# A change to a kernel

A Trainium2 kernel in raw Bass. Each change is traced through the code before it is run; then its result is given, and at the end why.

## The inputs

From the reference program:

~~~python
kernel_name = 'mk_seq_preln_d2_jaxref_r4_fa5cc8'
~~~

The reference program's inputs, by name, type and shape:

~~~text
L0_attn_hidden_states: float32 [16, 512, 256]
L0_attn_w_q: float32 [256, 256]
L0_attn_w_k: float32 [256, 256]
L0_attn_w_v: float32 [256, 256]
L0_attn_w_o: float32 [256, 256]
L0_ffn_fast_b: float32 [16, 16]
L0_ffn_w_fc: float32 [1024, 256]
L0_ffn_w_proj: float32 [256, 1024]
L0_ffn_u: float32 [1024, 16]
L0_ffn_v: float32 [16, 256]
L0_ffn_gate: float32 []
L1_attn_qkv_w: float32 [768, 256]
L1_attn_qkv_b: float32 [768]
L1_attn_out_w: float32 [256, 256]
L1_attn_out_b: float32 [256]
L1_ffn_W_in: float32 [2040, 256]
L1_ffn_b_in: float32 [2040]
L1_ffn_W_out: float32 [256, 2040]
~~~

## The kernel

This version passes the check below. Parts that the changes do not touch are left out, as marked.

~~~python
import concourse.bass as bass
from concourse import mybir
from contextlib import ExitStack
import numpy as np
F32 = mybir.dt.float32
F16 = mybir.dt.float16
ACT = mybir.ActivationFunctionType
ALU = mybir.AluOpType
AX = mybir.AxisListType
P = 128
B, S, D = 16, 512, 256
T = S // P
KD = D // P
H = 16
HD = D // H
HH = P // HD
G = 4
NG = H // G
QSCALE = HD ** -0.5
BLK = 256
F0 = 1024
M0 = F0 // P
PAR, DEPTH = 8, 7
NODES = 2 ** (DEPTH + 1) - 1
INNER = 2 ** DEPTH - 1
LEAVES = NODES - INNER
EPS = 1e-5
RANK = 16
HI, LO = 0, 1
QPART = [HI, HI, LO]
KPART = [HI, LO, HI]
SLOTS = len(QPART)
WS = 64.0
HALF = 64
MROW = SLOTS * HD
NMR = 3 * (S // BLK)
KROWS = MROW + NMR
PAIR = 2
PAIRS = B // PAIR
PHASES = 8
ATT = {0: 0, 1: 1, 4: 2, 5: 3}
NATT = len(ATT)
UNITS = PAIR * M0
TREES = PAIR * PAR
LEAD = 7
ROWS = G * NMR
def build(nc, t, out):
    ctx = ExitStack()
    with ctx:
        def sb(name, shape, dt=F32):
            return ctx.enter_context(nc.sbuf_tensor(name, shape, dt))
        def sem(name):
            return ctx.enter_context(nc.semaphore(name))
# ... lines 54 to 108 left out
        def halves(q):
            return x[q][:].rearrange("p (a b) d -> p a (b d)", a=2)
# ... lines 111 to 120 left out
        ps = ctx.enter_context(nc.psum_tensor("ps", [P, 8, S], F32))
# ... lines 122 to 135 left out
        x_in = [sem(f"x_in{q}") for q in range(PAIR)]
# ... lines 137 to 151 left out
        stack = [sem("stack0"), sem("stack1")]
# ... lines 153 to 157 left out
        mstack = [sem("mstack0"), sem("mstack1")]
# ... lines 159 to 200 left out
        ALL_IN = 16 * (len(loads) - PAIR)
# ... lines 202 to 208 left out
        TERN = 18
        NORM = {0: 0, 1: 1, 2: 2, 4: 3, 3: 4, 5: 5, 6: 6, 7: 7}
        DONE = {0: 0, 2: 1, 1: 2, 3: 3, 4: 4, 5: 5, 6: 6, 7: 7}
        T_BANK = {0: (7, 6), 1: (6, 7), 2: (1, 7), 3: (6, 7), 4: (0, 1), 5: (6, 7), 6: (1, 7), 7: (7, 6)}
        Q_BANK = {0: (6, 7, 6, 7), 1: (7, 7, 7, 7), 4: (0, 1, 6, 7), 5: (7, 7, 7, 7)}
        V_BANK = {0: (6, 7), 1: (7, 7), 4: (0, 1), 5: (7, 7)}
        N_BANK = {0: (7, 7, 7, 7), 1: (7, 0, 1, 7), 4: (7, 7, 7, 7), 5: (7, 6, 7, 6)}
        A_BANK = {0: (7, 0), 1: (0, 1), 4: (7, 0), 5: (7, 6)}
        P_BANK = {0: (1, 0), 1: (7, 6), 4: (1, 0), 5: (7, 6)}
        FFN = {2: 0, 3: 1, 6: 2, 7: 3}
        NFFN = len(FFN)
# ... lines 220 to 224 left out
        def sel_at(a, leaf):
            return bank[leaf if a < TREES - 4 else 6 + leaf]
        @block.sync
        def _(sp):
            for dst, src in loads[:-PAIR]:
                sp.dma_start(dst, src).then_inc(w_in, 16)
            for q in range(PAIR):
                sp.dma_start(*loads[len(loads) - PAIR + q]).then_inc(y_out[q], 16)
            def load(q, wrap):
                sp.dma_start(x[q][:], t["x"][bass.ds(wrap * PAIR + q, 1)].rearrange("o (t p) d -> p (o t) d", p=P)).then_inc(x_in[q], 16)
            load(0, 0)
            load(1, 0)
            sp.wait_ge(w_lo, len(w_parts))
            for half in range(2):
                sp.dma_start(kst[half * HALF + MROW:half * HALF + KROWS].rearrange("p q a s -> p (q a) s"),
                             t["krows"].bitcast(F16).rearrange("r (a s) -> r a s", a=H)).then_inc(krows_in, 16)
            def stack_up(n, ai, c):
                hf, (dst, slots) = c // 2, ((qst, QPART), (kst, KPART))[c % 2]
                for part in (HI, LO):
                    sp.wait_ge((qk_hi, qk_lo)[part], n * 4 + (c + 1))
                    for s in range(SLOTS):
                        if slots[s] == part:
                            for half in range(2):
                                sp.dma_start(dst[half * HALF + s * HD:half * HALF + (s + 1) * HD, ai % 2, hf * G:(hf + 1) * G, :],
                                             parts[half * HALF:(half + 1) * HALF, part, c, :]).then_inc(stack[hf], 16)
            def rows_up(n, ai, g):
                sp.wait_ge(mrow_sb, n * NG + (g + 1))
                for half in range(2):
                    sp.dma_start(qst[half * HALF + MROW:half * HALF + KROWS, ai % 2, 2 * g:2 * g + 2, :],
                                 nrow[half * (ROWS // 2):(half + 1) * (ROWS // 2), g % 2, :]).then_inc(mstack[g % 2], 16)
            def send(b, q):
                sp.wait_ge(x_upd, (b * PHASES + 6 + q) * 2 + 2)
                sp.dma_start(out[bass.ds(b * PAIR + q, 1)].rearrange("o (t p) d -> p (o t) d", p=P),
                             xs[q].rearrange("p a (b d) -> p (a b) d", b=2)).then_inc(y_out[q], 16)
            def replace(b, q):
                sp.wait_ge(ln_h, b * (PHASES * T) + (7 + q) * T)
                sp.dma_start(xs[q], halves(q)).then_inc(x_kept[q], 16)
                sp.wait_ge(x_kept[q], b * 16 + 16)
                load(q, (b + 1) % PAIRS)
            for c in range(4):
                stack_up(0, 0, c)
            rows_up(0, 0, 0)
            with sp.Fori(0, PAIRS) as b:
                for ai in range(NATT):
                    n = b * NATT + ai
                    if ai % 2 == 0:
                        rows_up(n, ai, 1)
                        stack_up(n + 1, ai + 1, 0)
                        stack_up(n + 1, ai + 1, 1)
                        rows_up(n, ai, 2)
                        rows_up(n, ai, 3)
                        stack_up(n + 1, ai + 1, 2)
                        stack_up(n + 1, ai + 1, 3)
                        rows_up(n + 1, ai + 1, 0)
                    else:
                        for g in range(1, NG):
                            rows_up(n, ai, g)
                    if ai == 1:
                        for c in range(4):
                            stack_up(n + 1, ai + 1, c)
                        rows_up(n + 1, ai + 1, 0)
                sp.wait_ge(pv_step, b * (NATT * H) + NATT * H)
                replace(b, 0)
                replace(b, 1)
                n4 = (b + 1) * NATT
                stack_up(n4, 0, 0)
                stack_up(n4, 0, 1)
                send(b, 0)
                stack_up(n4, 0, 2)
                stack_up(n4, 0, 3)
                rows_up(n4, 0, 0)
                send(b, 1)
            for q in range(PAIR):
                sp.wait_ge(y_out[q], 16 * PAIRS + 16)
            for q in range(PAIR):
                sp.wait_ge(x_in[q], 16 * (PAIRS + 1))
                sp.wait_ge(stack[q], (16 * 4 * SLOTS) * (PAIRS * NATT + 1))
            sp.wait_ge(mstack[0], 64 * PAIRS * NATT + 32)
        @block.gpsimd
        def _(pool):
            nc.gpsimd.memset(mhalf[:], -0.5).then_inc(pool_set, 1)
            nc.gpsimd.memset(zero[:], 0.0).then_inc(pool_set, 1)
            pool.wait_ge(pool_set, 2)
            pool.wait_ge(w_in, ALL_IN)
            def rstd_of(b, ph):
                pool.wait_ge(ln_mv, (b * PHASES + NORM[ph]) * 7 + 7)
                nc.gpsimd.tensor_tensor(rstd[:], vpe[:], mhalf[:], ALU.pow).then_inc(ln_rstd, 1)
            def qk_low(n, c):
                pool.wait_ge(qk_sb, n * 4 + (c + 1))
                nc.gpsimd.tensor_tensor(parts[:, LO, c, :], qk[:, c % 2, :], parts[:, HI, c, :], ALU.subtract).then_inc(qk_lo, 1)
            def split_maxima(n, l, g):
                u, k = g % 2, n * (4 * NG) + 4 * g
                pool.wait_ge(max_rd, n * (H * T) + (g + 1) * (G * T))
                a = nmax[:, u] if l == 0 else nmax[:, u, :, 0:1, :].to_broadcast([P, T * 2, 2, 2])
                nc.gpsimd.tensor_tensor(np_[:, u, :, 0], a, zero[:].to_broadcast([P, T * 2, 2, 2]), ALU.add).then_inc(msplit, 1)
                pool.wait_ge(msplit, k + 1)
                nc.gpsimd.tensor_tensor(nres[:, u], a, np_[:, u, :, 0], ALU.subtract).then_inc(msplit, 1)
                pool.wait_ge(msplit, k + 2)
                nc.gpsimd.tensor_tensor(np_[:, u, :, 1], nres[:, u], zero[:].to_broadcast([P, T * 2, 2, 2]), ALU.add).then_inc(msplit, 1)
                pool.wait_ge(msplit, k + 3)
                nc.gpsimd.tensor_tensor(np_[:, u, :, 2], nres[:, u], np_[:, u, :, 1], ALU.subtract).then_inc(msplit, 1)
            def add_bias(b, q):
                pool.wait_ge(ln_h, b * (PHASES * T) + (NORM[4 + q] + 1) * T)
                nc.gpsimd.tensor_tensor(x[q][:], x[q][:], bo[:].rearrange("p (o d) -> p o d", o=1).to_broadcast([P, T, D]),
                                        ALU.add).then_inc(xb_done, 1)
            def square(b, c):
                pool.wait_ge(relu_rd, b * UNITS + (c + 1))
                nc.gpsimd.tensor_tensor(r2[:, c % 4, :], rr[:, c % 4, :], rr[:, c % 4, :], ALU.mult).then_inc(sq, 1)
            def square_low(b, c):
                pool.wait_ge(sq_hi, b * UNITS + (c + 1))
                nc.gpsimd.tensor_tensor(rlo[:, c % M0, :], r2[:, c % 4, :], rhi[:, c % M0, :], ALU.subtract).then_inc(sq_lo, 1)
            def ffn_residual(b, q):
                for half in range(2):
                    pool.wait_ge(scl_mul, (b * PAIR + q) * 2 + (half + 1))
                    nc.gpsimd.tensor_tensor(halves(q)[:, half, :], scaled[:, half, :], halves(q)[:, half, :], ALU.add).then_inc(x_upd, 1)
            def attention_even(b, ph):
                n, l = b * NATT + ATT[ph], ph // 4
                if l:
                    rstd_of(b, 5)
                split_maxima(n, l, 1)
                qk_low(n + 1, 0)
                split_maxima(n, l, 2)
                qk_low(n + 1, 1)
                split_maxima(n, l, 3)
                if l:
                    add_bias(b, 0)
                qk_low(n + 1, 2)
                split_maxima(n + 1, l, 0)
                qk_low(n + 1, 3)
            def attention_odd(b, ph):
                n, l = b * NATT + ATT[ph], ph // 4
                split_maxima(n, l, 1)
                split_maxima(n, l, 2)
                split_maxima(n, l, 3)
                if l:
                    add_bias(b, 1)
                rstd_of(b, ph + 1)
            def leaf_low(b, a):
                for leaf, rows in ((0, INNER), (1, LEAVES)):
                    pool.wait_ge(mhi_sb, b * (2 * TREES) + (2 * a + leaf + 1))
                    nc.gpsimd.tensor_tensor(mlo[0:rows, a % 2, leaf, :], masked[0:rows, a % 2, leaf, :],
                                            mhi[0:rows, a % 2, leaf, :], ALU.subtract).then_inc(mlo_sb, 1)
            rstd_of(0, 0)
            for c in range(4):
                qk_low(0, c)
            split_maxima(0, 0, 0)
            rstd_of(0, 1)
            with pool.Fori(0, PAIRS) as b:
                attention_even(b, 0)
                attention_odd(b, 1)
                for c in range(M0):
                    square(b, c)
                ffn_residual(b, 0)
                rstd_of(b, 4)
                rstd_of(b, 3)
                n2 = b * NATT + 2
                for c in range(4):
                    qk_low(n2, c)
                square(b, 8)
                square(b, 9)
# ... lines 385 to 387 left out
                    square_low(b, c - 1)
                split_maxima(n2, 1, 0)
                square(b, 15)
                square_low(b, 14)
                square_low(b, 15)
                ffn_residual(b, 1)
                attention_even(b, 4)
                attention_odd(b, 5)
                n4 = (b + 1) * NATT
                for a in range(TREES):
                    if a == 5:
                        rstd_of(b, 7)
                    if a == 6:
                        rstd_of(b + 1, 0)
                    if a == 9:
                        qk_low(n4, 0)
                        qk_low(n4, 1)
                    if a == 10:
                        rstd_of(b + 1, 1)
                    if a == 11:
                        qk_low(n4, 2)
                        qk_low(n4, 3)
                    leaf_low(b, a)
                    if a == 14:
                        split_maxima(n4, 0, 0)
        @block.scalar
        def _(act):
            act.wait_ge(w_in, ALL_IN)
            nc.scalar.activation(wabs, raw_fc.rearrange("p k n -> p (k n)"), ACT.Abs).then_inc(abs_done, 1)
            act.wait_ge(mean_ps, 2)
            nc.scalar.activation(wabs, raw_pr.rearrange("p k n -> p (k n)"), ACT.Abs).then_inc(abs_done, 1)
            act.wait_ge(g1_ps, 2)
            nc.scalar.activation(g1, ps[0:RANK, 4:6, :].rearrange("p a s -> p (a s)"), ACT.Copy).then_inc(g1_sb, 1)
            for i, (raw, hi, lo) in enumerate(w_parts):
                if i == len(w_parts) - 1:
                    act.wait_ge(tern, TERN)
                nc.scalar.activation(hi, raw, ACT.Copy, scale=WS).then_inc(w_hi, 1)
            def hT_high(b, ph, k):
                act.wait_ge(hT_ps, (b * PHASES + NORM[ph]) * KD + (k + 1))
                nc.scalar.activation(hT[ph % 2][:, HI, k, :], bank[T_BANK[ph][k]], ACT.Copy).then_inc(hT_hi, 1)
            def qk_read(n, ph, c):
                l = ph // 4
                act.wait_ge(qk_ps, n * 4 + (c + 1))
                scale = (1.0 if c % 2 else QSCALE) / WS
                bias = bqk[:, c:c + 1] if l else 0.0
                src = bank[Q_BANK[ph][c]]
                nc.scalar.activation(parts[:, HI, c, :], src, ACT.Identity, scale=scale, bias=bias).then_inc(qk_hi, 1)
                if c >= 2:
                    act.wait_ge(qk_lo, n * 4 + (c - 1))
                nc.scalar.activation(qk[:, c % 2, :], src, ACT.Identity, scale=scale, bias=bias).then_inc(qk_sb, 1)
            def values(n, ph, j):
                act.wait_ge(v_ps, n * 2 + (j + 1))
                nc.scalar.activation(vn[:, ph % 2, 2 * j:2 * j + 2, :, 0:HD].rearrange("p t a d -> p (t a) d"),
                                     bank[V_BANK[ph][j]].rearrange("p (a d) -> p a d", d=HD), ACT.Copy, scale=1.0 / WS).then_inc(v_sb, 1)
            def row_read(n, g):
                act.wait_ge(mrow_ps, n * NG + (g + 1))
                if g >= 2:
                    act.wait_ge(mstack[g % 2], n * (2 * 32) + 32 * (g // 2))
                nc.scalar.activation(nrow[:, g % 2, :], row_bank[:, 0:S], ACT.Copy).then_inc(mrow_sb, 1)
            def out_read(n, ph, g):
                act.wait_ge(pv_step, n * H + (g + 1) * T)
                nc.scalar.activation(oT[:, group_at(ph, g), :], bank[6], ACT.Copy).then_inc(oT_sb, 1)
            def attn_high(n, ph, k):
                act.wait_ge(aT_ps, n * KD + (k + 1))
                nc.scalar.activation(hT[ph % 2][:, HI, k, :], bank[A_BANK[ph][k]], ACT.Copy).then_inc(aT_hi, 1)
            def exps(b, ph, s, hf):
                n, g = b * NATT + ATT[ph], s // G
                act.wait_ge(exp_ps, n * (2 * H) + (2 * s + hf + 1))
                if ph == 0 and s == 4 and hf == 1:
                    for q in range(PAIR):
                        act.wait_ge(y_out[q], b * 16 + 16)
                nc.scalar.activation(probs[:, g % 2, 2 * hf:2 * hf + 2, s % G, :],
                                     ps[:, 2 + 2 * hf:4 + 2 * hf, :], ACT.Exp).then_inc(exp_rd, 1)
            def attention_even(b, ph):
                n, nxt = b * NATT + ATT[ph], ph + 1
                for s in range(H):
                    exps(b, ph, s, 0)
                    if s % G == 3 and s > 3:
                        out_read(n, ph, s // G - 1)
                    exps(b, ph, s, 1)
                    if s % G == 1:
                        row_read(*((n, (s + 3) // G) if s < 13 else (n + 1, 0)))
                    if s in (1, 2):
                        hT_high(b, nxt, s - 1)
                    if s in (3, 4):
                        qk_read(n + 1, nxt, s - 3)
                    if s in (7, 8) and nxt < 4:
                        values(n + 1, nxt, s - 7)
                    if s in (11, 12):
                        qk_read(n + 1, nxt, s - 9)
            def attention_odd(b, ph):
                n, nxt = b * NATT + ATT[ph], ph + 1
                for s in range(H):
                    exps(b, ph, s, 0)
                    if s == 3:
                        out_read(n - 1, ph - 1, NG - 1)
                    if s % G == 3 and s > 3:
                        out_read(n, ph, s // G - 1)
                    exps(b, ph, s, 1)
                    if s % G == 1 and s < 13:
                        row_read(n, (s + 3) // G)
                    if s in (8, 9):
                        attn_high(n - 1, ph - 1, s - 8)
                    if s == 14:
                        hT_high(b, nxt, 0)
                        hT_high(b, nxt, 1)
            def relu(b, c):
                act.wait_ge(fc_ps, b * UNITS + (c + 1))
                if c >= 4:
                    act.wait_ge(sq, b * UNITS + (c - 3))
                nc.scalar.activation(rr[:, c % 4, :], bank[2 + c % 2], ACT.Relu, scale=1.0 / WS).then_inc(relu_rd, 1)
            def square_high(b, c):
                act.wait_ge(sq, b * UNITS + (c + 1))
                nc.scalar.activation(rhi[:, c % M0, :], r2[:, c % 4, :], ACT.Copy).then_inc(sq_hi, 1)
            hT_high(0, 0, 0)
            hT_high(0, 0, 1)
            qk_read(0, 0, 0)
            qk_read(0, 0, 1)
            values(0, 0, 0)
            values(0, 0, 1)
            qk_read(0, 0, 2)
            qk_read(0, 0, 3)
            row_read(0, 0)
            with act.Fori(0, PAIRS) as b:
                attention_even(b, 0)
                attention_odd(b, 1)
                n1 = b * NATT + 1
                relu(b, 0)
                relu(b, 1)
                square_high(b, 0)
                relu(b, 2)
                square_high(b, 1)
                out_read(n1, 1, NG - 1)
                for c in range(3, M0):
                    relu(b, c)
                    square_high(b, c - 1)
                square_high(b, M0 - 1)
                attn_high(n1, 1, 0)
                attn_high(n1, 1, 1)
                n2 = b * NATT + 2
                hT_high(b, 4, 0)
                hT_high(b, 4, 1)
# ... lines 530 to 541 left out
                square_high(b, 15)
                row_read(n2, 0)
                attention_even(b, 4)
                attention_odd(b, 5)
                n3, n4 = b * NATT + 3, (b + 1) * NATT
                for a in range(TREES):
                    for leaf, rows in ((1, LEAVES), (0, INNER)):
                        if leaf:
                            act.wait_ge(lg_ps, b * (2 * TREES) + (2 * a + 2))
                            if a >= 2:
                                act.wait_ge(masked_sb, b * (2 * TREES) + 2 * (a - 1))
                        else:
                            act.wait_ge(dec_sb, b * TREES + (a + 1))
                        nc.scalar.activation(actv[0:rows, a % 2, leaf, :], bank[2 + leaf][0:rows], ACT.Silu, scale=1.0 / WS,
                                             bias=bin_[0:rows, a % PAR, leaf:leaf + 1]).then_inc(lg_act, 1)
                    if a == 1:
                        out_read(n3, 5, NG - 1)
                    if a == 3:
                        attn_high(n3, 5, 0)
                        attn_high(n3, 5, 1)
                    if a == 6:
                        hT_high(b, 7, 0)
                        hT_high(b, 7, 1)
                    if a == 8:
                        hT_high(b + 1, 0, 0)
                        hT_high(b + 1, 0, 1)
                    if a == 9:
                        qk_read(n4, 0, 0)
                        qk_read(n4, 0, 1)
                    if a == 10:
                        values(n4, 0, 0)
                        values(n4, 0, 1)
                    if a == 11:
                        qk_read(n4, 0, 2)
                        qk_read(n4, 0, 3)
                    for leaf, rows in ((0, INNER), (1, LEAVES)):
                        act.wait_ge(masked_sb, b * (2 * TREES) + (2 * a + leaf + 1))
                        nc.scalar.activation(mhi[0:rows, a % 2, leaf, :], masked[0:rows, a % 2, leaf, :], ACT.Copy).then_inc(mhi_sb, 1)
                row_read(n4, 0)
        @block.vector
        def _(dve):
            dve.wait_ge(w_in, ALL_IN)
            nc.vector.memset(onesf, 1.0 / D).then_inc(ones_set, 1)
            nc.vector.memset(onesp, 1.0 / F0).then_inc(ones_set, 1)
            nc.vector.tensor_scalar_mul(bqk[:, 0:4:2], bqk[:, 0:4:2], QSCALE).then_inc(ones_set, 1)
            nc.vector.tensor_scalar_mul(binw[:], bin_[:], WS).then_inc(ones_set, 1)
            v3 = lambda a, k, w: a[:, 0:k * w].rearrange("p (k n) -> p k n", k=k)
            bc = lambda a, k, w: a[:, 0:w].rearrange("p (o n) -> p o n", o=1).to_broadcast([P, k, w])
            dve.wait_ge(mean_ps, 2)
            nc.vector.tensor_scalar_max(scl, ps[:, 0:2, :].rearrange("p a s -> p (a s)"), 1e-5).then_inc(tern, 1)
            dve.wait_ge(tern, 1)
# ... lines 593 to 629 left out
            def arrived(b, q):
                dve.wait_ge(x_in[q], b * 16 + 16)
                for tt in range(T):
                    stats_of(q, tt)
            def moments(b, ph):
                m = b * PHASES + NORM[ph]
                even, odd = stats[:, :, 0:3], stats[:, :, 3:6]
                dve.wait_ge(ln_stats, m * T + T)
                nc.vector.tensor_tensor(mean[:], even[:, :, 1], odd[:, :, 1], ALU.add).then_inc(ln_mv, 1)
                nc.vector.tensor_tensor(dif[:], even[:, :, 1], odd[:, :, 1], ALU.subtract).then_inc(ln_mv, 1)
                nc.vector.tensor_tensor(vpe[:], even[:, :, 2], odd[:, :, 2], ALU.add).then_inc(ln_mv, 1)
                dve.wait_ge(ln_mv, m * 7 + 3)
                nc.vector.tensor_scalar(mean[:], mean[:], 0.5, None, ALU.mult).then_inc(ln_mv, 1)
                nc.vector.tensor_tensor(dif[:], dif[:], dif[:], ALU.mult).then_inc(ln_mv, 1)
                nc.vector.tensor_scalar(vpe[:], vpe[:], 1.0 / D, EPS, ALU.mult, ALU.add).then_inc(ln_mv, 1)
                dve.wait_ge(ln_mv, m * 7 + 6)
                nc.vector.scalar_tensor_tensor(vpe[:], dif[:], 0.25, vpe[:], ALU.mult, ALU.add).then_inc(ln_mv, 1)
            def normalise(b, ph):
                dve.wait_ge(ln_rstd, b * PHASES + (NORM[ph] + 1))
                for tt in range(T):
                    nc.vector.tensor_scalar(h[:, tt, :], x[ph % 2][:, tt, :], mean[:, tt:tt + 1], rstd[:, tt:tt + 1],
                                            ALU.subtract, ALU.mult).then_inc(ln_h, 1)
            def hT_low(b, ph, k):
                dve.wait_ge(hT_hi, (b * PHASES + NORM[ph]) * KD + (k + 1))
                nc.vector.tensor_tensor(hT[ph % 2][:, LO, k, :], bank[T_BANK[ph][k]], hT[ph % 2][:, HI, k, :], ALU.subtract).then_inc(hT_lo, 1)
            def values(n, ph, j):
                dve.wait_ge(v_ps, n * 2 + (j + 1))
                nc.vector.scalar_tensor_tensor(
                    vn[:, ph % 2, 2 * j:2 * j + 2, :, 0:HD],
                    bank[V_BANK[ph][j]].rearrange("p (t a d) -> p t a d", t=2, d=HD), 1.0 / WS,
                    bv[:].rearrange("p (o a d) -> p o a d", o=1, d=HD).to_broadcast([P, 2, H, HD]), ALU.mult, ALU.add).then_inc(v_sb, 1)
# ... lines 661 to 681 left out
            def attn_residual(b, ph, half):
                q = ph % 2
                dve.wait_ge(proj_ps, (b * NATT + ATT[ph]) * 2 + (half + 1))
                if ph // 4 == 1:
                    dve.wait_ge(xb_done, b * PAIR + (q + 1))
# ... lines 687 to 697 left out
            def tree_residual(b, q):
                dve.wait_ge(x_kept[q], b * 16 + 16)
                for half in range(2):
                    dve.wait_ge(acc_ps, (b * NFFN + 2 + q) * 2 + (half + 1))
                    nc.vector.scalar_tensor_tensor(xs[q][:, half, :], bank[4 + half], 1.0 / WS, xs[q][:, half, :],
                                                   ALU.mult, ALU.add).then_inc(x_upd, 1)
# ... lines 704 to 706 left out
            def attention_even(b, ph):
                n, l, nxt = b * NATT + ATT[ph], ph // 4, ph + 1
                for s in range(H):
                    ahead = (n, l, s + LEAD) if s + LEAD < H else (n + 1, l, s + LEAD - H)
                    maxima(*ahead, (0, 1))
                    if s == 0 and l:
                        stats_after(b, 3, 0)
                        stats_after(b, 3, 1)
                    if s == 1 and l:
                        normalise(b, 5)
                    if s in (2, 3):
                        hT_low(b, nxt, s - 2)
                    if s in (8, 9) and l:
                        values(n + 1, nxt, s - 8)
                    maxima(*ahead, (2, 3))
                    if s == 0 and l:
                        moments(b, 5)
            def attention_odd(b, ph):
                n, l, nxt = b * NATT + ATT[ph], ph // 4, ph + 1
                for s in range(H):
                    if s + LEAD < H:
                        maxima(n, l, s + LEAD, (0, 1))
                    if s in (4, 5):
                        natural(n - 1, ph - 1, s - 4)
                    if s in (7, 8):
                        natural(n - 1, ph - 1, s - 5)
                    if s in (9, 10):
                        attn_low(n - 1, ph - 1, s - 9)
                    if s in (11, 12):
                        attn_residual(b, ph - 1, s - 11)
                        stats_after(b, ph - 1, s - 11)
                    if s == 12:
                        moments(b, nxt)
                        normalise(b, nxt)
                    if s == 15:
                        hT_low(b, nxt, 0)
                        hT_low(b, nxt, 1)
                    if s + LEAD < H:
                        maxima(n, l, s + LEAD, (2, 3))
            arrived(0, 0)
            moments(0, 0)
            normalise(0, 0)
            hT_low(0, 0, 0)
            hT_low(0, 0, 1)
            for e in range(LEAD):
                maxima(0, 0, e, range(T))
            arrived(0, 1)
            moments(0, 1)
            normalise(0, 1)
            with dve.Fori(0, PAIRS) as b:
                attention_even(b, 0)
                attention_odd(b, 1)
                n1 = b * NATT + 1
                square_low(b, 0)
                square_low(b, 1)
                for tt in range(3):
                    natural(n1, 1, tt)
                square_low(b, 2)
                natural(n1, 1, 3)
                for c in range(3, M0):
                    square_low(b, c)
                ffn_scale(b, 0)
# ... lines 769 to 781 left out
                normalise(b, 3)
                n2 = b * NATT + 2
                hT_low(b, 3, 0)
                hT_low(b, 3, 1)
# ... lines 786 to 793 left out
                attention_odd(b, 5)
                n3, n4 = b * NATT + 3, (b + 1) * NATT
                def lead_tiles(i):
                    e, tt = lead[i]
                    maxima(n4, 0, e, (tt, tt + 1))
                for a in range(TREES):
# ... lines 800 to 806 left out
                            natural(n3, 5, tt)
                    if a == 3:
                        attn_low(n3, 5, 0)
                        attn_low(n3, 5, 1)
                    if a == 4:
                        attn_residual(b, 5, 0)
                        stats_after(b, 5, 0)
                        attn_residual(b, 5, 1)
                        stats_after(b, 5, 1)
                    if a == 5:
                        moments(b, 7)
                        normalise(b, 7)
                    if a == 6:
                        hT_low(b, 7, 0)
                        hT_low(b, 7, 1)
                        arrived(b + 1, 0)
                        moments(b + 1, 0)
                    if a == 7:
                        normalise(b + 1, 0)
                    if a == 8:
                        hT_low(b + 1, 0, 0)
                        hT_low(b + 1, 0, 1)
                    if a == 9:
                        tree_residual(b, 0)
                    if a == 10:
                        arrived(b + 1, 1)
                        moments(b + 1, 1)
                    if a == 12:
                        lead_tiles(0)
                    if a > 12:
                        lead_tiles(2 + 3 * (a - 13))
                        lead_tiles(3 + 3 * (a - 13))
                    for leaf, rows in ((0, INNER), (1, LEAVES)):
                        dve.wait_ge(sel_ps, b * (2 * TREES) + (2 * a + leaf + 1))
                        dve.wait_ge(lg_act, b * (2 * TREES) + (2 * a + 2))
                        if a >= 2:
                            dve.wait_ge(mlo_sb, b * (2 * TREES) + (2 * (a - 2) + leaf + 1))
                        nc.vector.scalar_tensor_tensor(
                            masked[0:rows, a % 2, leaf, :], sel_at(a, leaf)[0:rows], thr[0:rows, leaf:leaf + 1],
                            actv[0:rows, a % 2, leaf, :], ALU.is_equal, ALU.mult).then_inc(masked_sb, 1)
                    if a == 10:
                        normalise(b + 1, 1)
                    if a >= 12:
                        lead_tiles(1 + 3 * (a - 12))
                lead_tiles(11)
                tree_residual(b, 1)
                lead_tiles(12)
                lead_tiles(13)
        @block.tensor
        def _(pe):
            mm = nc.tensor.matmul
            pe.wait_ge(w_in, ALL_IN)
            pe.wait_ge(ones_set, 4)
            pe.wait_ge(abs_done, 1)
            for j in range(2):
                for k in range(KD):
                    i = mm(bank[j], onesf, wabs[:, k * F0 + j * S:k * F0 + (j + 1) * S], start=k == 0, stop=k == KD - 1)
                i.then_inc(mean_ps, 1)
            pe.wait_ge(abs_done, 2)
            for k in range(M0):
# ... lines 867 to 878 left out
            PRODUCTS = ((HI, HI), (LO, HI), (HI, LO))
            def by_weight(out_ps, w, col, width, src, arrive=None):
                for k in range(KD):
                    if arrive:
                        arrive(k)
                    for i, (a, c) in enumerate(PRODUCTS):
                        ins = mm(out_ps, w[:, a, k, col:col + width], src[:, c, k, :], start=k + i == 0, stop=k == KD - 1 and i == 2)
                return ins
            def by_token(out_ps, w, tt, src):
# ... lines 888 to 891 left out
            def transposed(b, ph, k):
                m = b * PHASES + NORM[ph]
                pe.wait_ge(ln_h, m * T + T)
                for tt in range(T):
                    i = nc.tensor.transpose(bank[T_BANK[ph][k]][:, tt * P:(tt + 1) * P], h[:, tt, k * P:(k + 1) * P], idf[:])
                i.then_inc(hT_ps, 1)
            def hT_read(b, ph, k):
                pe.wait_ge(hT_hi, (b * PHASES + NORM[ph]) * KD + (k + 1))
                pe.wait_ge(hT_lo, (b * PHASES + NORM[ph]) * KD + (k + 1))
            def qk_unit(n, ph, c, part=None):
                l, out_ps = ph // 4, bank[Q_BANK[ph][c]]
                for k in range(KD):
                    if part in (None, k):
                        for i, (a, d) in enumerate(PRODUCTS):
                            ins = mm(out_ps, (wq, wk)[c % 2][l][:, a, k, c // 2 * P:c // 2 * P + P], hT[ph % 2][:, d, k, :],
                                     start=k + i == 0, stop=k == KD - 1 and i == 2)
                if part in (None, KD - 1):
                    ins.then_inc(qk_ps, 1)
            def v_unit(n, ph, j, part=None):
                l = ph // 4
                for i in range(2):
                    if part in (None, i):
                        ins = by_token(bank[V_BANK[ph][j]][:, i * D:(i + 1) * D], wv[l], 2 * j + i, hT[ph % 2])
                if part in (None, 1):
                    ins.then_inc(v_ps, 1)
            def maxima(n, ai, e, tt, first=True):
                v = T * e + tt
                if first and e % (2 * G) == 0 and tt == 0:
                    pe.wait_ge(stack[e // (2 * G)], n * (16 * 4 * SLOTS) + 16 * 4 * SLOTS)
                if first or v >= 2:
                    pe.wait_ge(max_rd, n * (H * T) + (v - 1))
                lo, hi = e % 2 * HALF, e % 2 * HALF + MROW
                mm(bank[tt % 2], qst[lo:hi, ai % 2, e // 2, tt * P:(tt + 1) * P], kst[lo:hi, ai % 2, e // 2, :],
                   start=True, stop=True).then_inc(max_ps, 1)
            def maxima_rows(n, g):
                pe.wait_ge(msplit, n * (4 * NG) + 4 * (g + 1))
                for tt in range(T):
                    i = nc.tensor.transpose(row_bank[:, tt * P:(tt + 1) * P], npart[:, g % 2, tt, :], idb[:])
                i.then_inc(mrow_ps, 1)
# ... lines 931 to 945 left out
            def natural(n, ph, tt):
                for g in range(NG):
                    i = nc.tensor.transpose(bank[N_BANK[ph][tt]][:, g * P:(g + 1) * P], oT[:, group_at(ph, g), tt * P:(tt + 1) * P], idf[:])
                i.then_inc(nat_ps, 1)
# ... lines 950 to 970 left out
            def attention_even(b, ph):
                ai, nxt = ATT[ph], ph + 1
                n = b * NATT + ai
                for s in range(H):
                    ahead = (n, ai, s + LEAD) if s + LEAD < H else (n + 1, ai + 1, s + LEAD - H)
                    if s % G == 0:
                        g = s // G
                        pe.wait_ge(mstack[g % 2], n * (2 * 32) + 32 * (g // 2 + 1))
                    pair_of_tiles(b, ph, n, ahead, s, 0)
                    if s >= G:
                        weighted(n, ai, s // G - 1, s % G)
                    pair_of_tiles(b, ph, n, ahead, s, 1)
                    if s == 1:
                        maxima_rows(n, 1)
                        transposed(b, nxt, 0)
                    if s == 2:
                        pe.wait_ge(mrow_sb, n * NG + 2)
                        transposed(b, nxt, 1)
                    if s == 3:
                        hT_read(b, nxt, 0)
                        hT_read(b, nxt, 1)
                        qk_unit(n + 1, nxt, 0)
                    if s == 4:
                        pe.wait_ge(qk_sb, (n + 1) * 4 + 1)
                        qk_unit(n + 1, nxt, 1)
                    if s == 5:
                        pe.wait_ge(qk_sb, (n + 1) * 4 + 2)
                        maxima_rows(n, 2)
                    if s == 6:
                        pe.wait_ge(mrow_sb, n * NG + 3)
                        v_unit(n + 1, nxt, 0, 0)
                    if s == 7:
                        v_unit(n + 1, nxt, 0, 1)
                    if s == 8:
                        pe.wait_ge(v_sb, (n + 1) * 2 + 1)
                        v_unit(n + 1, nxt, 1)
                    if s == 9:
                        pe.wait_ge(v_sb, (n + 1) * 2 + 2)
                        maxima_rows(n, 3)
                    if s == 10:
                        pe.wait_ge(mrow_sb, n * NG + 4)
                        qk_unit(n + 1, nxt, 2, 0)
                    if s == 11:
                        qk_unit(n + 1, nxt, 2, 1)
                    if s == 12:
                        pe.wait_ge(qk_sb, (n + 1) * 4 + 3)
                        qk_unit(n + 1, nxt, 3)
                    if s == 13:
                        pe.wait_ge(qk_sb, (n + 1) * 4 + 4)
                        maxima_rows(n + 1, 0)
            def attention_odd(b, ph):
                ai, nxt = ATT[ph], ph + 1
                n = b * NATT + ai
                for s in range(H):
                    ahead = (n, ai, s + LEAD) if s + LEAD < H else None
                    if s % G == 0:
                        g = s // G
                        pe.wait_ge(mstack[g % 2], n * (2 * 32) + 32 * (g // 2 + 1))
                    pair_of_tiles(b, ph, n, ahead, s, 0)
                    if s < G:
# ... lines 1031 to 1103 left out
            def tree_sum(b, a):
                c = a % PAR
                for leaf, rows in ((0, INNER), (1, LEAVES)):
                    pe.wait_ge(mlo_sb, b * (2 * TREES) + (2 * a + leaf + 1))
                    for tt in range(T):
                        for j, (part, w) in enumerate(((mhi, HI), (mhi, LO), (mlo, HI))):
                            i = mm(bank[4 + tt // 2][:, tt % 2 * D:(tt % 2 + 1) * D], part[0:rows, a % 2, leaf, tt * P:(tt + 1) * P],
                                   wout[0:rows, w, c, leaf, :], start=c == 0 and leaf == 0 and j == 0 and tt % 2 == 0,
                                   stop=c == PAR - 1 and leaf == 1 and j == 2, skip_group_check=True)
                        if c == PAR - 1 and leaf == 1 and tt % 2:
                            i.then_inc(acc_ps, 1)
            transposed(0, 0, 0)
# ... lines 1116 to 1123 left out
            v_unit(0, 0, 1)
            pe.wait_ge(v_sb, 1)
            qk_unit(0, 0, 2)
            pe.wait_ge(v_sb, 2)
            qk_unit(0, 0, 3)
            pe.wait_ge(stack[0], 16 * 4 * SLOTS)
            for e in range(LEAD):
                for tt in range(T):
                    maxima(0, 0, e, tt, False)
                if e == 4:
                    pe.wait_ge(qk_sb, 4)
                    maxima_rows(0, 0)
            with pe.Fori(0, PAIRS) as b:
                attention_even(b, 0)
                attention_odd(b, 1)
                n1, n2 = b * NATT + 1, b * NATT + 2
                weighted(n1, 1, NG - 1, 0)
                hidden(b, 0)
                weighted(n1, 1, NG - 1, 1)
                hidden(b, 1)
                weighted(n1, 1, NG - 1, 2)
                hidden(b, 2)
                weighted(n1, 1, NG - 1, 3)
                project(b, 0)
                hidden(b, 3)
# ... lines 1149 to 1189 left out
                lead = [(e, tt) for e in range(LEAD) for tt in (0, 2)]
                def lead_tiles(n, ai, i):
                    e, tt = lead[i]
                    maxima(n, ai, e, tt)
                    maxima(n, ai, e, tt + 1)
# ... lines 1195 to 1219 left out
                pe.wait_ge(qk_sb, n2 * 4 + 4)
                maxima_rows(n2, 0)
                lead_tiles(n2, 2, 12)
                lead_tiles(n2, 2, 13)
                attention_even(b, 4)
                attention_odd(b, 5)
                n3, n4 = b * NATT + 3, (b + 1) * NATT
                weighted(n3, 3, NG - 1, 0)
                for a in range(TREES):
# ... lines 1229 to 1237 left out
                        natural(n3, 5, 1)
                    if a == 3:
                        pe.wait_ge(attn_sb, n3 * T + T)
                        attn_T(n3, 5, 0)
                        attn_T(n3, 5, 1)
                    if a == 4:
                        pe.wait_ge(aT_hi, n3 * KD + KD)
                        pe.wait_ge(aT_lo, n3 * KD + KD)
                        projected(n3, 5, 0)
                    if a == 6:
                        transposed(b, 7, 0)
                        transposed(b, 7, 1)
                    if a == 8:
                        transposed(b + 1, 0, 0)
                        transposed(b + 1, 0, 1)
                    if a == 9:
                        hT_read(b + 1, 0, 0)
                        hT_read(b + 1, 0, 1)
                        qk_unit(n4, 0, 0)
                    if a == 10:
                        pe.wait_ge(qk_sb, n4 * 4 + 1)
                        v_unit(n4, 0, 0)
                    if a == 11:
                        pe.wait_ge(v_sb, n4 * 2 + 1)
                        qk_unit(n4, 0, 2)
                    if a >= 13:
                        lead_tiles(n4, 0, 2 + 3 * (a - 13))
                    if a == PAR + 2:
                        pe.wait_ge(x_upd, (b * PHASES + 6) * 2 + 2)
                    if a >= 2:
                        tree_sum(b, a - 2)
                    if a == 2:
                        pe.wait_ge(attn_sb, n3 * T + 1)
                        natural(n3, 5, 2)
                        pe.wait_ge(attn_sb, n3 * T + 2)
                        natural(n3, 5, 3)
                    if a == 4:
                        projected(n3, 5, 1)
                    if a == 9:
                        qk_unit(n4, 0, 1)
                    if a == 10:
                        pe.wait_ge(qk_sb, n4 * 4 + 2)
                        v_unit(n4, 0, 1)
                    if a == 11:
                        pe.wait_ge(v_sb, n4 * 2 + 2)
                        qk_unit(n4, 0, 3)
                    if a == 12:
                        pe.wait_ge(masked_sb, b * (2 * TREES) + 2 * a)
                        pe.wait_ge(qk_sb, n4 * 4 + 4)
                    if a >= 12:
                        lead_tiles(n4, 0, 0 if a == 12 else 3 + 3 * (a - 13))
                    select(b, a)
                    if a >= 12:
                        lead_tiles(n4, 0, 1 + 3 * (a - 12))
                tree_sum(b, TREES - 2)
                lead_tiles(n4, 0, 11)
                pe.wait_ge(masked_sb, b * (2 * TREES) + 2 * TREES)
                maxima_rows(n4, 0)
                tree_sum(b, TREES - 1)
                lead_tiles(n4, 0, 12)
                lead_tiles(n4, 0, 13)
                pe.wait_ge(x_upd, (b + 1) * (2 * PHASES))
def bits(c):
    return c.astype(np.float16).view(np.uint16)
def constants():
    anc = np.zeros((INNER, NODES), np.float32)
    right = np.zeros(NODES, np.float32)
    for node in range(NODES):
        c = node
        while c:
            parent = (c - 1) // 2
            turn = c - 2 * parent - 1
            anc[parent, node] = 1.0 if turn else -1.0
# ... lines 1311 to 1323 left out
def kernel(**inp):
    import concourse.bacc as _bacc
    from concourse.bass_utils import run_bass_kernel_spmd as _run
    a = {k: np.asarray(v) for k, v in inp.items()}
    qkv_b = a["L1_attn_qkv_b"]
# ... lines 1329 to 1349 left out
    for name, v in data.items():
        arrays[f"in_{name}"] = np.ascontiguousarray(v)
        t[name] = nc.dram_tensor(f"in_{name}", v.shape, mybir.dt.from_np(v.dtype), kind="ExternalInput").ap()
    out = nc.dram_tensor("out_0", (B, S, D), F32, kind="ExternalOutput").ap()
# ... lines 1354 to 1357 left out
~~~

## The check

Each version is built for the chip and then run in the instruction-level simulator with its race detector on. The run must end, and the outputs must be finite and agree with the reference within bounds. A version can fail by a data race, a semaphore race, a deadlock, NaN or inf, wrong values, a read of memory that it has not written, or a refusal by the build. The simulator fills memory that was never written with NaN and refuses most reads of bytes that still belong to an earlier tile.

## Change 1, to the kernel above

~~~diff
--- before.py
+++ after.py
@@ -260,11 +260,14 @@
                 sp.wait_ge(ln_h, b * (PHASES * T) + (7 + q) * T)
                 sp.dma_start(xs[q], halves(q)).then_inc(x_kept[q], 16)
                 sp.wait_ge(x_kept[q], b * 16 + 16)
-                load(q, (b + 1) % PAIRS)
+                if b + 1 < PAIRS:
+                    if more:
+                        load(q, b + 1)
             for c in range(4):
                 stack_up(0, 0, c)
             rows_up(0, 0, 0)
-            with sp.Fori(0, PAIRS) as b:
+            for b in range(PAIRS):
+                more = b + 1 < PAIRS
                 for ai in range(NATT):
                     n = b * NATT + ai
                     if ai % 2 == 0:
@@ -287,19 +290,21 @@
                 replace(b, 0)
                 replace(b, 1)
                 n4 = (b + 1) * NATT
-                stack_up(n4, 0, 0)
-                stack_up(n4, 0, 1)
+                if more:
+                    stack_up(n4, 0, 0)
+                    stack_up(n4, 0, 1)
                 send(b, 0)
-                stack_up(n4, 0, 2)
-                stack_up(n4, 0, 3)
-                rows_up(n4, 0, 0)
+                if more:
+                    stack_up(n4, 0, 2)
+                    stack_up(n4, 0, 3)
+                    rows_up(n4, 0, 0)
                 send(b, 1)
             for q in range(PAIR):
                 sp.wait_ge(y_out[q], 16 * PAIRS + 16)
             for q in range(PAIR):
-                sp.wait_ge(x_in[q], 16 * (PAIRS + 1))
-                sp.wait_ge(stack[q], (16 * 4 * SLOTS) * (PAIRS * NATT + 1))
-            sp.wait_ge(mstack[0], 64 * PAIRS * NATT + 32)
+                sp.wait_ge(x_in[q], 16 * PAIRS)
+                sp.wait_ge(stack[q], (16 * 4 * SLOTS) * (PAIRS * NATT))
+            sp.wait_ge(mstack[0], 64 * PAIRS * NATT)
         @block.gpsimd
         def _(pool):
             nc.gpsimd.memset(mhalf[:], -0.5).then_inc(pool_set, 1)
@@ -369,7 +374,8 @@
                 qk_low(0, c)
             split_maxima(0, 0, 0)
             rstd_of(0, 1)
-            with pool.Fori(0, PAIRS) as b:
+            for b in range(PAIRS):
+                more = b + 1 < PAIRS
                 attention_even(b, 0)
                 attention_odd(b, 1)
                 for c in range(M0):
@@ -397,18 +403,18 @@
                 for a in range(TREES):
                     if a == 5:
                         rstd_of(b, 7)
-                    if a == 6:
+                    if more and a == 6:
                         rstd_of(b + 1, 0)
-                    if a == 9:
+                    if more and a == 9:
                         qk_low(n4, 0)
                         qk_low(n4, 1)
-                    if a == 10:
+                    if more and a == 10:
                         rstd_of(b + 1, 1)
-                    if a == 11:
+                    if more and a == 11:
                         qk_low(n4, 2)
                         qk_low(n4, 3)
                     leaf_low(b, a)
-                    if a == 14:
+                    if more and a == 14:
                         split_maxima(n4, 0, 0)
         @block.scalar
         def _(act):
@@ -508,7 +514,8 @@
             qk_read(0, 0, 2)
             qk_read(0, 0, 3)
             row_read(0, 0)
-            with act.Fori(0, PAIRS) as b:
+            for b in range(PAIRS):
+                more = b + 1 < PAIRS
                 attention_even(b, 0)
                 attention_odd(b, 1)
                 n1 = b * NATT + 1
@@ -562,22 +569,23 @@
                     if a == 6:
                         hT_high(b, 7, 0)
                         hT_high(b, 7, 1)
-                    if a == 8:
+                    if more and a == 8:
                         hT_high(b + 1, 0, 0)
                         hT_high(b + 1, 0, 1)
-                    if a == 9:
+                    if more and a == 9:
                         qk_read(n4, 0, 0)
                         qk_read(n4, 0, 1)
-                    if a == 10:
+                    if more and a == 10:
                         values(n4, 0, 0)
                         values(n4, 0, 1)
-                    if a == 11:
+                    if more and a == 11:
                         qk_read(n4, 0, 2)
                         qk_read(n4, 0, 3)
                     for leaf, rows in ((0, INNER), (1, LEAVES)):
                         act.wait_ge(masked_sb, b * (2 * TREES) + (2 * a + leaf + 1))
                         nc.scalar.activation(mhi[0:rows, a % 2, leaf, :], masked[0:rows, a % 2, leaf, :], ACT.Copy).then_inc(mhi_sb, 1)
-                row_read(n4, 0)
+                if more:
+                    row_read(n4, 0)
         @block.vector
         def _(dve):
             dve.wait_ge(w_in, ALL_IN)
@@ -753,7 +761,8 @@
             arrived(0, 1)
             moments(0, 1)
             normalise(0, 1)
-            with dve.Fori(0, PAIRS) as b:
+            for b in range(PAIRS):
+                more = b + 1 < PAIRS
                 attention_even(b, 0)
                 attention_odd(b, 1)
                 n1 = b * NATT + 1
@@ -816,24 +825,24 @@
                     if a == 5:
                         moments(b, 7)
                         normalise(b, 7)
-                    if a == 6:
+                    if more and a == 6:
                         hT_low(b, 7, 0)
                         hT_low(b, 7, 1)
                         arrived(b + 1, 0)
                         moments(b + 1, 0)
-                    if a == 7:
+                    if more and a == 7:
                         normalise(b + 1, 0)
-                    if a == 8:
+                    if more and a == 8:
                         hT_low(b + 1, 0, 0)
                         hT_low(b + 1, 0, 1)
                     if a == 9:
                         tree_residual(b, 0)
-                    if a == 10:
+                    if more and a == 10:
                         arrived(b + 1, 1)
                         moments(b + 1, 1)
-                    if a == 12:
+                    if more and a == 12:
                         lead_tiles(0)
-                    if a > 12:
+                    if more and a > 12:
                         lead_tiles(2 + 3 * (a - 13))
                         lead_tiles(3 + 3 * (a - 13))
                     for leaf, rows in ((0, INNER), (1, LEAVES)):
@@ -844,14 +853,16 @@
                         nc.vector.scalar_tensor_tensor(
                             masked[0:rows, a % 2, leaf, :], sel_at(a, leaf)[0:rows], thr[0:rows, leaf:leaf + 1],
                             actv[0:rows, a % 2, leaf, :], ALU.is_equal, ALU.mult).then_inc(masked_sb, 1)
-                    if a == 10:
+                    if more and a == 10:
                         normalise(b + 1, 1)
-                    if a >= 12:
+                    if more and a >= 12:
                         lead_tiles(1 + 3 * (a - 12))
-                lead_tiles(11)
+                if more:
+                    lead_tiles(11)
                 tree_residual(b, 1)
-                lead_tiles(12)
-                lead_tiles(13)
+                if more:
+                    lead_tiles(12)
+                    lead_tiles(13)
         @block.tensor
         def _(pe):
             mm = nc.tensor.matmul
@@ -1133,7 +1144,8 @@
                 if e == 4:
                     pe.wait_ge(qk_sb, 4)
                     maxima_rows(0, 0)
-            with pe.Fori(0, PAIRS) as b:
+            for b in range(PAIRS):
+                more = b + 1 < PAIRS
                 attention_even(b, 0)
                 attention_odd(b, 1)
                 n1, n2 = b * NATT + 1, b * NATT + 2
@@ -1247,20 +1259,20 @@
                     if a == 6:
                         transposed(b, 7, 0)
                         transposed(b, 7, 1)
-                    if a == 8:
+                    if more and a == 8:
                         transposed(b + 1, 0, 0)
                         transposed(b + 1, 0, 1)
-                    if a == 9:
+                    if more and a == 9:
                         hT_read(b + 1, 0, 0)
                         hT_read(b + 1, 0, 1)
                         qk_unit(n4, 0, 0)
-                    if a == 10:
+                    if more and a == 10:
                         pe.wait_ge(qk_sb, n4 * 4 + 1)
                         v_unit(n4, 0, 0)
-                    if a == 11:
+                    if more and a == 11:
                         pe.wait_ge(v_sb, n4 * 2 + 1)
                         qk_unit(n4, 0, 2)
-                    if a >= 13:
+                    if more and a >= 13:
                         lead_tiles(n4, 0, 2 + 3 * (a - 13))
                     if a == PAR + 2:
                         pe.wait_ge(x_upd, (b * PHASES + 6) * 2 + 2)
@@ -1273,29 +1285,32 @@
                         natural(n3, 5, 3)
                     if a == 4:
                         projected(n3, 5, 1)
-                    if a == 9:
+                    if more and a == 9:
                         qk_unit(n4, 0, 1)
-                    if a == 10:
+                    if more and a == 10:
                         pe.wait_ge(qk_sb, n4 * 4 + 2)
                         v_unit(n4, 0, 1)
-                    if a == 11:
+                    if more and a == 11:
                         pe.wait_ge(v_sb, n4 * 2 + 2)
                         qk_unit(n4, 0, 3)
-                    if a == 12:
+                    if more and a == 12:
                         pe.wait_ge(masked_sb, b * (2 * TREES) + 2 * a)
                         pe.wait_ge(qk_sb, n4 * 4 + 4)
-                    if a >= 12:
+                    if more and a >= 12:
                         lead_tiles(n4, 0, 0 if a == 12 else 3 + 3 * (a - 13))
                     select(b, a)
-                    if a >= 12:
+                    if more and a >= 12:
                         lead_tiles(n4, 0, 1 + 3 * (a - 12))
                 tree_sum(b, TREES - 2)
-                lead_tiles(n4, 0, 11)
+                if more:
+                    lead_tiles(n4, 0, 11)
                 pe.wait_ge(masked_sb, b * (2 * TREES) + 2 * TREES)
-                maxima_rows(n4, 0)
+                if more:
+                    maxima_rows(n4, 0)
                 tree_sum(b, TREES - 1)
-                lead_tiles(n4, 0, 12)
-                lead_tiles(n4, 0, 13)
+                if more:
+                    lead_tiles(n4, 0, 12)
+                    lead_tiles(n4, 0, 13)
                 pe.wait_ge(x_upd, (b + 1) * (2 * PHASES))
 def bits(c):
     return c.astype(np.float16).view(np.uint16)
~~~

### Trace

1. The hunks in order.
 - sync: `replace` loads only when `b + 1 < PAIRS` and `more`. `Fori` becomes a Python `for` with `more`. The four `stack_up(n4, ...)` and `rows_up(n4, 0, 0)` are guarded. The final waits on x_in, stack and mstack shrink.
 - gpsimd: a Python loop. Guarded are `rstd_of(b + 1, 0)`, `rstd_of(b + 1, 1)`, `qk_low(n4, ...)` and `split_maxima(n4, 0, 0)` (ln_rstd, qk_lo, msplit).
 - scalar: a Python loop. Guarded are `hT_high(b + 1, 0, ..)`, `qk_read(n4..)`, `values(n4..)` and `row_read(n4, 0)` (hT_hi, qk_hi, qk_sb, v_sb, mrow_sb).
 - vector: a Python loop. Guards cover the bodies at a == 6, 7, 8, 10, the `lead_tiles` and the second a == 10 body (hT_lo, ln_stats, ln_mv, ln_h, max_rd).
 - tensor: a Python loop. Guards cover the b + 1 transposes, the n4 qk/v units, `lead_tiles`, two waits at a == 12 and `maxima_rows(n4, 0)` (hT_ps, qk_ps, v_ps, max_ps, mrow_ps).

2. Python loop and scope. `more` is assigned inside each engine function. `replace` is nested in the sync function and first called inside the loop, after `more = b + 1 < PAIRS`, so the name is bound. `bass.ds(b * PAIR + q, 1)` receives plain ints 0..15. The threshold expressions become constants with the same values: for b = 3, `b * (NATT * H) + NATT * H` = 192 + 64 = 256. For b = 0..6, `more` is true and every guard passes, so the instruction sequence equals the old one.

3. Sync's final waits. Is x_in[q] able to reach its threshold? There is one load before the loop and one for each b = 0..6: 8 loads, 128 = `16 * PAIRS`. For stack, `stack_up` now runs for n = 0..31. Each half receives 2 values of c, 3 slots and 2 halves, which is 12 DMAs or 192 per n, and `16 * 4 * SLOTS` = 192. The total 32 * 192 equals the new constant. mstack[0] takes g = 0 and g = 2 at 32 each, so 64 * 32, equal to `64 * PAIRS * NATT`. These three agree. y_out[q]: 16 from the weight load and 8 sends give 144 = `16 * PAIRS + 16`.

4. Does a removed x load leave a waiter? The only waiter on x_in in the dve function is `arrived`. `arrived(b + 1, 0)` and `arrived(b + 1, 1)` are both under `more`, with highest threshold 7 * 16 + 16 = 128 at b = 6. Met by the eighth load.

5. gpsimd in the last trip, b = 7. `rstd_of(b, 7)` at a == 5 stays and needs ln_mv (56 + 7) * 7 + 7 = 448. DVE's `moments(b, 7)` at a == 5 is unguarded and gives it, with 64 phases of 7. `leaf_low(b, a)` stays for every a. `split_maxima(n4, 0, 0)` loses its input max_rd from dve `lead_tiles`, and both are guarded together. The pool list is consistent.

6. scalar, b = 7. `hT_high(b, 7, 0)` and `hT_high(b, 7, 1)` at a == 6 stay unguarded and need hT_ps (56 + 7) * 2 + 1 = 127 and 128. PE's `transposed(b, 7, 0)` and `transposed(b, 7, 1)` at a == 6 are also unguarded. Each waits `ln_h, m * T + T` = 63 * 4 + 4 = 256. DVE's `normalise(b, 7)` at a == 5 is unguarded and supplies it. ACT therefore raises hT_hi to 128. Next-batch work such as `qk_read(n4, 0, 0)` is skipped where PE's `qk_unit(n4, 0, 0)` is skipped.

7. dve, b = 7, a == 6. The changed line is `if more and a == 6:` and its body is
 `hT_low(b, 7, 0)`, `hT_low(b, 7, 1)`, `arrived(b + 1, 0)`, `moments(b + 1, 0)`.
 The last two belong to the next batch. Do the first two? They carry `b`, not `b + 1`: phase 7 of the current pair, the second sequence's tree layer. On the other engines the matching phase 7 calls are not guarded (step 6). With `more` false, DVE emits neither for b = 7.

8. Count of hT_lo. NORM maps the eight phases to 0..7, and each phase has KD = 2 increments. Before the change, through b = 7 phase 7, hT_lo reached (56 + 7) * 2 + 2 = 128. Batches 0..6 give 112 and phases 0..6 of b = 7 give 14, so 126 is the new ceiling. No other printed DVE line increments hT_lo; the b + 1 calls at a == 8 are for phase 0 and are also skipped.

9. Who needs 127 and 128? `hT_read(b, ph, k)` executes `pe.wait_ge(hT_lo, (b * PHASES + NORM[ph]) * KD + (k + 1))`. For b = 7, ph = 7 this is 127 for k = 0 and 128 for k = 1. The call of `hT_read(b, 7, ..)` is not in the printed lines (lines 1229 to 1237 and the bodies of `logits` and `select` are left out). What is printed is that the LO half of `hT[1]` for phase 7 is made only by these two DVE calls, and PRODUCTS contains (HI, LO), which reads the LO source. Trees a = 8..15 belong to q = 1 and take their logits from phase 7. PE is the reader of hT, and the hT_lo wait of `hT_read` is the printed means of ordering that read behind DVE.

10. Can anything rescue the wait? The semaphore stays at 126 and no later increment exists in the last trip. PE would stop at the phase 7 read, before `lg_ps` for a = 8. ACT then waits on `lg_ps` at 7 * 32 + 2 * 8 + 2 = 242. DVE waits on `lg_act`, Pool on `mhi_sb`, and sync in `send(7, 1)` on x_upd (56 + 7) * 2 + 2 = 128, which `tree_residual(7, 1)` never gives. All five queues stand still. Batches 0..6 are unaffected, since `more` is true.

11. Remaining places. The vector guards at 7, 8, 10 and >= 12 name only b + 1 or n4. `tree_residual(b, 0)` at a == 9 stays outside the guard, as does `tree_residual(b, 1)`. On PE, the waits skipped at a == 12 (`masked_sb` at b * 32 + 24, `qk_sb` at n4 * 4 + 4) protect banks 0 and 1 for `lead_tiles` and banks 6 and 7 after the n4 qk units. In the last trip those tiles and units are absent. The order of `select(b, 12)` on banks 6 and 7 after the phase 7 transposes, for which `T_BANK[7]` is (7, 6), would also rest on a phase 7 hT wait. No other missing producer is found.

12. Weighing. One fault: two DVE calls of the current batch were swept under a guard meant for the next batch, leaving hT_lo at 126 against needs of 127 and 128. If the unseen phase 7 read carries the hT_lo wait, the run stops on every schedule. If it did not, stale LO data from phase 5 would be read, giving wrong values instead; that is the weaker alternative. The forecast is a hang in the last batch.

Verdict before the run: it deadlocks (chance of passing: 2 in 100).

### Result

The version deadlocked.

~~~text
DeadlockException: Deadlock detected!
simulate(): machine quiescent with 23 timeline(s) still parked — deadlock:
  core 0 I-1589: parked on SemWait { wait: SyncWait { sync_type: semaphore, id: 153, ant_name: Some("x_upd"), wait_mode: sem_ge_imm, wait_value: Some(126), wait_reg: None }, receive_overhead_ns: 0 }
  core 0 I-17446: parked on SemWait { wait: SyncWait { sync_type: semaphore, id: 159, ant_name: Some("lg_ps"), wait_mode: sem_ge_imm, wait_value: Some(241), wait_reg: None }, receive_overhead_ns: 11 }
  core 0 I-3974: parked on SemWait { wait: SyncWait { sync_type: semaphore, id: 164, ant_name: Some("mhi_sb"), wait_mode: sem_ge_imm, wait_value: Some(241), wait_reg: None }, receive_overhead_ns: 35 }
  core 0 I-39904: parked on SemWait { wait: SyncWait { sync_type: semaphore, id: 123, ant_name: Some("hT_lo"), wait_mode: sem_ge_imm, wait_value: Some(127), wait_reg: None }, receive_overhead_ns: 29 }
[cut]
~~~

## Trying a fix

Steps 7 to 9 found this fault. The message's PE wait, hT_lo at least 127, is the phase 7 read of b = 7 for k = 0, against the ceiling of 126; lg_ps 241, mhi_sb 241 and x_upd 126 are the queues standing behind it.

~~~diff
--- before.py
+++ after.py
@@ -826,7 +826,8 @@
                         moments(b, 7)
                         normalise(b, 7)
-                    if more and a == 6:
+                    if a == 6:
                         hT_low(b, 7, 0)
                         hT_low(b, 7, 1)
+                    if more and a == 6:
                         arrived(b + 1, 0)
                         moments(b + 1, 0)
~~~

With `hT_low(b, 7, 0)` and `hT_low(b, 7, 1)` outside the guard, DVE raises hT_lo to 128 in the last trip, so PE, ACT, Pool and sync can go on. Trips 0 to 6 keep their order. The risk is a second fault in the last trip that the hang hid: the skipped `masked_sb` wait at a == 12, or a left-out line that still waits for work of the next batch. The printed counts show neither, so a pass is likely. Chance of passing: 88 in 100.

The patched version passed the check.

The run confirms that the two freed `hT_low` calls close the hang and that no second fault stood behind it in the simulator; the patched version was not run on a chip. The patch cures the fault and gives up no part of the change. The only waits it brings back are the two `hT_hi` waits inside `hT_low`, which the kernel before the change also had. The try names the phase 7 read as PE's stopping point; that call is in left-out lines, though the arguments of `hT_read` fit it.

## Why change 1 failed

The rule, from the code and the simulator's message: a `wait_ge` whose count exceeds all increments ever issued can never pass. Before the change, `if a == 6:` stood without `more`, so every trip issued both `hT_low` calls for phase 7. A chip would hang too (not run): no engine ever issues the missing increments.

The trace in hindsight. The forecast was right, by the true cause. Steps 7 to 9 decided it. Step 10 is false in "sync in `send(7, 1)` on x_upd (56 + 7) * 2 + 2 = 128": sync stops earlier, at `send(7, 0)`, on (56 + 6) * 2 + 2 = 126, as the message shows. Step 10 is also false in "DVE waits on `lg_act`": by elimination DVE is the engine parked on `lg_ps` 241, likely in left-out lines ahead of its `lg_act` wait, since ACT's tree loop asks for 242 at a = 8. The phase 7 `hT_read` call is in left-out lines and was inferred; the wait for 127 bears it out. That also settles step 12's alternative of stale LO data: the read is behind the wait. The pass of the patched version agrees with step 11, which found no other missing producer.

To carry over. When a loop is unrolled and next-iteration work is guarded off in the last trip, check each call under every new guard for whether it takes b or b + 1, and recount the last trip's semaphore totals against the remaining waits.
